# A change to a kernel

A Trainium2 kernel in raw Bass. Each change is traced through the code before it is run; then its result is given, and at the end why.

## The inputs

From the reference program:

~~~python
kernel_name = 'mk_gnn_resnorm_d4_gnn_r8_53d14e'
~~~

The reference program's inputs, by name, type and shape:

~~~text
x: float32 [12500, 64]
src: int32 [200000]
dst: int32 [200000]
edge_attr_32: float32 [200000, 32]
edge_type_32: int32 [200000]
L0_gnn_W1_l: float32 [64, 64]
L0_gnn_b1: float32 [64]
L0_gnn_W1_r: float32 [64, 64]
L0_gnn_W2_l: float32 [64, 64]
L0_gnn_b2: float32 [64]
L0_gnn_W2_r: float32 [64, 64]
L2_gnn_relation_emb: float32 [32, 64]
L2_gnn_W: float32 [128, 64]
L3_gnn_W1: float32 [96, 64]
L3_gnn_b1: float32 [64]
L3_gnn_W2: float32 [64, 64]
L3_gnn_b2: float32 [64]
~~~

## The kernel

This version passes the check below. Parts that the changes do not touch are left out, as marked.

~~~python
from contextlib import ExitStack
import concourse.bass as bass
from concourse import mybir
ALU = mybir.AluOpType
ACT = mybir.ActivationFunctionType
AX = mybir.AxisListType.X
F32 = mybir.dt.float32
I32 = mybir.dt.int32
P = 128
NODES = 12500
EDGES = 200000
D = 64
EA = 32
REL = 32
NB = 100
ROWS = P * NB
PAD_NODE = 98 * P
G = 7
J = 1568
JG = J // G
T = (P * J + 99 * (P - 1)) // P
TG = T // G
BIG = 1.0e30
# ... lines 24 to 26 left out
class Chain:
    def __init__(self, eng, sem):
        self.eng, self.sem, self.n, self.loop = eng, sem, 0, 0
    def inc(self, ins):
        ins.then_inc(self.sem, 1)
        self.n += 1
    def wait(self):
        self.eng.wait_ge(self.sem, self.loop + self.n)
    def link(self, ins):
        self.inc(ins)
        self.wait()
    def enter(self, i, steps):
        self.loop, self.steps, self.at = i * steps, steps, self.n
    def leave(self, trips):
        assert self.n - self.at == self.steps, (self.n - self.at, self.steps)
        self.loop = 0
        self.n = self.at + self.steps * trips
def build(nc, A, out, debug=None):
    with ExitStack() as ctx:
        def sb(name, shape, dt=F32):
            return ctx.enter_context(nc.sbuf_tensor(name, shape, dt))
        def sem(name):
            return ctx.enter_context(nc.semaphore(name))
        def dram(name, shape, dt=F32):
            return nc.dram_tensor(name, shape, dt, kind="Internal").ap()
        NA = NB * D
        nodes = [sb(f"nodes{i}", [P, NB * (D + 1) if i == 3 else NA]) for i in range(5)]
        far = {o: sb(f"far_{o}", [P, T], I32) for o in "ds"}
        loc = {o: sb(f"loc_{o}", [P, T]) for o in "ds"}
        rel = sb("rel", [P, T])
        tblk_sb = sb("tblk", [33, TG * 8], I32)
        tblk = {"d": tblk_sb[0:1, :], "s": tblk_sb[32:33, :]}
        ident = sb("ident", [P, P])
        before = sb("before", [P, P])
        ones = sb("ones", [P, P])
        iota_n = sb("iota_n", [P, P])
        small = sb("small", [P, 8])
        cnt = sb("cnt", [P, NB])
        base = sb("base", [P, NB])
# ... lines 66 to 73 stand in the diff
        table = [dram(f"table{i}", [ROWS, 96 if i >= 2 else D]) for i in range(4)]
        s_const = sem("s_const")
        s_dma = sem("s_dma")
        dma_n = [0]
        s_v = sem("s_v")
        vn = [0]
        s_nop = sem("s_nop")
        s_scat = [sem(f"s_scat{h}") for h in range(2)]
        s_st = [sem(f"s_st{h}") for h in range(2)]
        s_ea = [sem(f"s_ea{h}") for h in range(2)]
        s_rd = [sem(f"s_rd{h}") for h in range(2)]
        s_cp = [sem(f"s_cp{h}") for h in range(2)]
        s_ac = [sem(f"s_ac{h}") for h in range(2)]
        s_pe = sem("s_pe")
        pen = [0]
        n_sort = {"ac": 0, "scat": 0, "st": 0, "rd": 0, "ea": 0}
        def pool_wait(pool, s, v):
            pool.wait_ge(s, v)
            pool.sem_inc(s_nop, 1)
        with nc.Block() as block:
            @block.gpsimd
            def _(pool):
                nc.gpsimd.iota(iota_n[:], pattern=[[1, P]], base=0, channel_multiplier=0,
                               allow_small_or_imprecise_dtypes=True).then_inc(s_const, 1)
                nc.gpsimd.memset(ident[:], 0.0).then_inc(s_const, 1)
                nc.gpsimd.memset(before[:], 0.0).then_inc(s_const, 1)
                nc.gpsimd.memset(ones[:], 1.0).then_inc(s_const, 1)
# ... lines 101 to 108 left out
        def sort(o):
            W = 2 + EA if o == "d" else 3
# ... lines 111 to 115 left out
            blkF, mask, scan, pos = view(1, 0), view(1, 1), view(1, 2), view(1, 3)
# ... lines 117 to 125 left out
            stage = [M[h][:, 0:G * W].rearrange("p (g w) -> p g w", w=W) if W <= 13 else
# ... lines 127 to 133 left out
            with nc.Block() as block:
                NFILL = TG // 6 + 1
                @block.sync
                def _(sp):
                    sp.dma_start(nearI, near_in).then_inc(s_dma, 16)
                    sp.dma_start(farI, far_in).then_inc(s_dma, 16)
                    if o == "s":
                        sp.dma_start(relI, A["typ"]).then_inc(s_dma, 16)
# ... lines 142 to 151 left out
                def _(pool):
                    pool.wait_ge(s_v, v0 + 1)
                    nc.gpsimd.iota(iota_t, pattern=[[1, T]], base=0, channel_multiplier=0,
                                   allow_small_or_imprecise_dtypes=True).then_inc(s_pe, 1)
                @block.vector
                def _(dve):
                    c = Chain(dve, s_v)
                    c.n = vn[0]
                    fr = fillI.rearrange("p (t w) -> p t w", w=W)
# ... lines 161 to 281 left out
                def _(pool):
                    with pool.Fori(0, TR, 1) as i:
                        for h in range(2):
                            pool_wait(pool, s_st[h], st0 + i + 1)
                            for k in range(G):
                                pool.indirect_dma_start(rec[:, :], bass.IndirectOffsetOnAxis(nidx[h][:, k:k + 1], 0),
                                                        stage[h][:, k, :], None).then_inc(s_scat[h], 16)
                    for h in range(2):
                        pool.wait_ge(s_scat[h], sc0 + 16 * G * TR)
# ... lines 291 to 295 left out
            CT = 49
# ... lines 297 to 300 left out
                def _(sp):
                    with sp.Fori(0, T // CT // 2, 1) as i:
                        for h in range(2):
                            sp.wait_ge(s_cp[h], cp0[0] + i * (PW) + 1)
                            sp.dma_start(buf[h], rv[:, bass.ds((2 * i + h) * (CT * W), CT * W)]).then_inc(s_rd[h], 16)
# ... lines 306 to 322 left out
        acc = nodes[3][:, 0:NB * (D + 1)].rearrange("p (b w) -> p b w", w=D + 1)
        X, H, Y, Z = (nodes[i][:, 0:NA].rearrange("p (b w) -> p b w", w=D) for i in (0, 1, 2, 4))
# ... lines 325 to 327 left out
        bias = {n: sb(f"b_{n}", [P, D]) for n in ("b0a", "b0b", "b3a")}
# ... lines 329 to 334 left out
        def node_linear(inA, scale, inB, w, bias_ap, relu, dst):
            K = P if inB is not None else D
            base_n = lin_n[0]
            R = NB // 4
            with nc.Block() as block:
                @block.vector
                def _(dve):
# ... lines 342 to 356 left out
                    def finish(i):
# ... lines 358 to 360 left out
                        if bias_ap is not None:
                            ins = nc.vector.tensor_tensor(dst[:, b4, :], src, bias_ap.unsqueeze(1).to_broadcast([P, 4, D]), ALU.add)
                        else:
                            ins = nc.vector.tensor_copy(dst[:, b4, :], src)
# ... lines 365 to 373 left out
                def _(pe):
                    def blocks(i, first):
# ... lines 376 to 378 left out
                        for k in range(4):
                            last = nc.tensor.transpose(ps[0][:, k * P:(k + 1) * P], ct[:, k, :], ident[:])
# ... lines 381 to 384 left out
                        for k in range(4):
                            last = nc.tensor.matmul(ps[2][:, k * D:(k + 1) * D], ctT[0:K, k * P:(k + 1) * P], w,
# ... lines 387 to 392 left out
                def _(act):
                    def copy(i, first):
                        act.wait_ge(s_lt, base_n + i + 1)
                        if not first:
                            act.wait_ge(s_lm, base_n + i)
                        nc.scalar.copy(ctT[0:K, :], ps[0][0:K, :]).then_inc(s_la, 1)
                    copy(0, True)
                    with act.Fori(1, R, 1) as i:
                        copy(i, False)
            lin_n[0] += R
        def vector_steps(f):
            with nc.Block() as block:
                @block.vector
                def _(dve):
                    c = Chain(dve, s_v)
                    c.n = vn[0]
                    f(c)
                    vn[0] = c.n
        def bc(v):
            return v[:, :].unsqueeze(2).to_broadcast([P, NB, D])
        s_sq = sem("s_sq")
        sq_n = [0]
        def root(v, r):
            with nc.Block() as block:
                @block.scalar
                def _(act):
                    nc.scalar.activation(r[:], v[:], ACT.Sqrt).then_inc(s_sq, 1)
                @block.vector
                def _(dve):
                    dve.wait_ge(s_sq, sq_n[0] + 1)
                    c = Chain(dve, s_v)
                    c.n = vn[0]
                    c.link(nc.vector.tensor_scalar(r[:], r[:], 1e-30, None, ALU.max))
                    c.link(nc.vector.reciprocal(nv[2][:], r[:]))
                    c.link(nc.vector.tensor_tensor(nv[2][:], v[:], nv[2][:], ALU.mult))
                    c.link(nc.vector.tensor_tensor(r[:], r[:], nv[2][:], ALU.add))
                    c.link(nc.vector.tensor_scalar(r[:], r[:], 0.5, None, ALU.mult))
                    vn[0] = c.n
            sq_n[0] += 1
        def layernorm(a, b, dst):
# ... lines 433 to 439 left out
            def scale(c):
                c.link(nc.vector.reciprocal(nv[1][:], nv[1][:]))
                c.link(nc.vector.tensor_tensor(dst, a, bc(nv[1]), ALU.mult))
            vector_steps(moments)
            root(nv[0], nv[1])
            vector_steps(scale)
        def l2norm(a, b, dst):
            def squares(c):
                c.link(nc.vector.tensor_tensor(b, a, a, ALU.mult))
                c.link(nc.vector.tensor_reduce(nv[0][:], b, AX, ALU.add))
            def scale(c):
                c.link(nc.vector.tensor_scalar(nv[1][:], nv[1][:], EPS_L2, None, ALU.max))
                c.link(nc.vector.reciprocal(nv[1][:], nv[1][:]))
                c.link(nc.vector.tensor_tensor(dst, a, bc(nv[1]), ALU.mult))
            vector_steps(squares)
            root(nv[0], nv[1])
            vector_steps(scale)
        def store_table(tab, parts):
            with nc.Block() as block:
                @block.sync
                def _(sp):
                    tv = tab.rearrange("(p b) w -> p b w", p=P)
                    for src, lo, hi in parts:
                        sp.dma_start(tv[:, :, lo:hi], src).then_inc(s_dma, 16)
# ... lines 464 to 470 stand in the diff
        iota_b = iota_n[:, :].unsqueeze(1).to_broadcast([P, G, P])
        def tile_blocks(engine, o, g):
            return nc.values_load_multi_w_load_instructions(
                tblk[o][:, bass.ds(g * 8, G)], engines=[engine], min_val=0, max_val=NB - 1,
                skip_runtime_bounds_check_because="a tile's block is a count of buckets minus one")[1]
        def stage_indices(act, o, i, h, first):
            g = 2 * i + h
            if not first:
                act.wait_ge(s_grp, n_g[0] + 2 * i + h - 1)
            nc.scalar.copy(nidx[h][:], far[o][:, bass.ds(g * G, G)]).then_inc(s_ix[h], 1)
        def gather_rows(pool, s_ga, tab, i, h, stride, w):
            pool_wait(pool, s_ix[h], n_ix[0] + i + 1)
            for k in range(G):
                pool.indirect_dma_start(M[h][:, k * stride:k * stride + w], None, tab[:, :],
                                        bass.IndirectOffsetOnAxis(nidx[h][:, k:k + 1], 0)).then_inc(s_ga[h], 16)
        def onehot(dve, o, i, h, first):
            g = 2 * i + h
            if not first:
                dve.wait_ge(s_grp, n_g[0] + 2 * i + h - 1)
            near = loc[o][:, bass.ds(g * G, G)].unsqueeze(2).to_broadcast([P, G, P])
            nc.vector.tensor_tensor(S[h][:].rearrange("p (g n) -> p g n", g=G), iota_b, near,
                                    ALU.is_equal).then_inc(s_oh, 1)
        def add_tiles(dve, o, i, h, bank):
            g = 2 * i + h
            blk = tile_blocks(mybir.EngineType.DVE, o, g)
            dve.wait_ge(s_grp, n_g[0] + g + 1)
            for k in range(G):
                a = acc[:, bass.ds(blk[k], 1), :]
                nc.vector.tensor_tensor(a, a, bank[:, k * 65:(k + 1) * 65].unsqueeze(1), ALU.add).then_inc(s_add, 1)
                dve.wait_ge(s_add, (n_acc[0] + g) * G + k + 1)
            dve.sem_inc(s_acc, 1)
        def seg_pass(o, tab):
            s_ga = ga[n_pass[0]]
            with nc.Block() as block:
                @block.scalar
                def _(act):
                    for h in range(2):
                        stage_indices(act, o, 0, h, True)
                    with act.Fori(1, R, 1) as i:
                        for h in range(2):
                            stage_indices(act, o, i, h, False)
                @block.gpsimd
                def _(pool):
                    with pool.Fori(0, R, 1) as i:
                        for h in range(2):
                            gather_rows(pool, s_ga, tab, i, h, 65, D)
                    for h in range(2):
                        pool.wait_ge(s_ga[h], 16 * G * R)
                @block.vector
                def _(dve):
                    onehot(dve, o, 0, 0, True)
                    onehot(dve, o, 0, 1, True)
                    add_tiles(dve, o, 0, 0, ps[0])
                    with dve.Fori(1, R, 1) as i:
                        onehot(dve, o, i, 0, False)
                        add_tiles(dve, o, i - 1, 1, ps[1])
                        onehot(dve, o, i, 1, False)
                        add_tiles(dve, o, i, 0, ps[0])
                    add_tiles(dve, o, R - 1, 1, ps[1])
                @block.tensor
                def _(pe):
                    def group(i, h, first):
                        g = 2 * i + h
                        pe.wait_ge(s_oh, n_g[0] + g + 1)
                        if not first:
                            pe.wait_ge(s_acc, n_acc[0] + g - 1)
                        pe.wait_ge(s_ga[h], 16 * G * (i + 1))
                        for k in range(G):
                            last = nc.tensor.matmul(ps[h][:, k * 65:(k + 1) * 65], S[h][:, k * P:(k + 1) * P],
                                                    M[h][:, k * 65:(k + 1) * 65], start=True, stop=True)
                        last.then_inc(s_grp, 1)
# ... lines 542 to 557 left out
        with nc.Block() as block:
            @block.sync
            def _(sp):
                sp.dma_start(X, A["x"].rearrange("(b p) w -> p b w", p=P)).then_inc(s_dma, 16)
                for n in wts:
                    sp.dma_start(wts[n][:], A[n]).then_inc(s_dma, 16)
                for n in bias:
                    sp.dma_start(bias[n][:], A[n].partition_broadcast(P)).then_inc(s_dma, 16)
                sp.wait_ge(s_dma, dma_n[0] + 16 * (1 + len(wts) + len(bias)))
# ... lines 567 to 583 left out
        vector_steps(lambda c: c.link(nc.vector.tensor_tensor(Y, Y, X, ALU.add)))
        layernorm(Y, H, X)
        if debug != "l0":
            def l1_start(c):
                c.inc(nc.vector.tensor_copy(Y, X))
                c.inc(nc.vector.tensor_copy(H, X))
                c.link(nc.vector.tensor_tensor(Z, X, bc(dinv), ALU.mult))
                clear_acc(c)
            vector_steps(l1_start)
            for layer in range(3):
                store_table(table[layer % 2], [(Z, 0, D)])
                seg_pass("s", table[layer % 2])
                def l1_step(c):
                    c.link(nc.vector.tensor_tensor(acc[:, :, 0:D], acc[:, :, 0:D], bc(dinv), ALU.mult))
                    c.link(nc.vector.tensor_tensor(H, acc[:, :, 0:D], H, ALU.add))
                def l1_next(c):
                    c.inc(nc.vector.tensor_tensor(Y, Y, H, ALU.add))
                    c.link(nc.vector.tensor_tensor(Z, H, bc(dinv), ALU.mult))
                    clear_acc(c)
                vector_steps(l1_step)
                l2norm(H, Z, H)
                vector_steps(l1_next)
            def l1_end(c):
# ... lines 607 to 770 stand in the diff
        with nc.Block() as block:
            @block.tensor
            def _(pe):
                nc.tensor.matmul(ps[0][0:D, 0:REL], wts["WT"][:, 0:D], wts["relT"][:], start=True, stop=True)
                nc.tensor.matmul(ps[0][0:D, REL:2 * REL], wts["WT"][:, D:2 * D], wts["relT"][:], start=True,
                                 stop=True).then_inc(s_pe, 1)
            @block.vector
            def _(dve):
                dve.wait_ge(s_pe, pen[0] + 1)
                nc.vector.tensor_copy(pq_w[:], ps[0][0:D, 0:2 * REL]).then_inc(s_v, 1)
                dve.wait_ge(s_v, vn[0] + 1)
        pen[0] += 1
        vn[0] += 1
# ... lines 784 to 800 stand in the diff
                c.link(nc.vector.tensor_tensor(Z, acc[:, :, 0:D], bc(nv[0]), ALU.mult))
                c.link(nc.vector.tensor_tensor(Y, Y, Z, ALU.add))
            vector_steps(hop_sum)
# ... lines 804 to 809 stand in the diff
        eb = [M[0][:, h * EW:(h + 1) * EW] for h in range(2)]
        eT, hT, uc = V[0], ST[1][0:D + 1, :], M[1][:, 0:G * D]
        q3 = {n: sem("s_m_" + n) for n in ("eb", "eb1", "st", "stc", "uc", "h", "hc", "m", "mc")}
        s_eb = [q3["eb"], q3["eb1"]]
        def edge_mlp_pass(U):
            q = q3
            rv = rec_d.rearrange("(p t) w -> p (t w)", p=P)
            WR = 2 + EA
            with nc.Block() as block:
                @block.sync
                def _(sp):
                    def load(i, h, first):
                        g = 2 * i + h
                        if not first:
                            sp.wait_ge(q["st"], g - 1)
                        sp.dma_start(eb[h], rv[:, bass.ds(g * (G * WR), G * WR)]).then_inc(s_eb[h], 16)
                    for h in range(2):
                        load(0, h, True)
                    with sp.Fori(1, R, 1) as i:
                        for h in range(2):
                            load(i, h, False)
                @block.vector
                def _(dve):
                    onehot(dve, "d", 0, 0, True)
                    onehot(dve, "d", 0, 1, True)
                    add_tiles(dve, "d", 0, 0, ps[7])
                    with dve.Fori(1, R, 1) as i:
                        onehot(dve, "d", i, 0, False)
                        add_tiles(dve, "d", i - 1, 1, ps[7])
                        onehot(dve, "d", i, 1, False)
                        add_tiles(dve, "d", i, 0, ps[7])
                    add_tiles(dve, "d", R - 1, 1, ps[7])
                @block.scalar
                def _(act):
                    def group(i, h, first):
                        g = 2 * i + h
                        blk = tile_blocks(mybir.EngineType.Activation, "d", g)
                        if not first:
                            act.wait_ge(q["h"], g)
                        for k in range(G):
                            nc.scalar.copy(uc[:, k * D:(k + 1) * D].unsqueeze(1),
                                           U[:, bass.ds(blk[k], 1), :]).then_inc(q["uc"], 1)
                        act.wait_ge(q["st"], g + 1)
                        nc.scalar.copy(ST[0][:, 0:512], ps[0][:, 0:512]).then_inc(q["stc"], 1)
                        nc.scalar.copy(ST[0][:, 512:G * P], ps[1][:, 0:G * P - 512]).then_inc(q["stc"], 1)
                        nc.scalar.copy(eT[0:EA, 0:512], ps[2][0:EA, 0:512]).then_inc(q["stc"], 1)
                        nc.scalar.copy(eT[0:EA, 512:G * P], ps[3][0:EA, 0:G * P - 512]).then_inc(q["stc"], 1)
# ... lines 857 to 862 left out
                        if not first:
                            act.wait_ge(s_grp, n_g[0] + g)
# ... lines 865 to 873 left out
                def _(pe):
                    def group(i, h, first):
# ... lines 876 to 883 left out
                        for k in range(G):
                            last = nc.tensor.transpose(ps[2 + k // 4][0:EA, (k % 4) * P:(k % 4 + 1) * P],
# ... lines 886 to 891 left out
                        for k in range(G):
# ... lines 893 to 895 left out
                            last = nc.tensor.matmul(o_ap, wts["w3b"][:], eT[0:EA, k * P:(k + 1) * P],
# ... lines 897 to 901 left out
                        for k in range(G):
                            last = nc.tensor.matmul(ps[6][:, k * D:(k + 1) * D], hT[:, k * P:(k + 1) * P],
# ... lines 904 to 908 left out
                        for k in range(G):
                            last = nc.tensor.matmul(ps[7][:, k * 65:(k + 1) * 65], S[h][:, k * P:(k + 1) * P],
# ... lines 911 to 932 left out
            def _(sp):
                sp.dma_start(out[0:97 * P, :].rearrange("(b p) w -> p b w", p=P), X[:, 0:97, :]).then_inc(s_dma, 16)
                sp.dma_start(out[97 * P:NODES, :], X[0:NODES - 97 * P, 97, :]).then_inc(s_dma, 16)
                sp.wait_ge(s_dma, dma_n[0] + 32)
# ... lines 937 to 970 left out
~~~

## The check

Each version is built for the chip and then run in the instruction-level simulator with its race detector on. The run must end, and the outputs must be finite and agree with the reference within bounds. A version can fail by a data race, a semaphore race, a deadlock, NaN or inf, wrong values, a read of memory that it has not written, or a refusal by the build. The simulator fills memory that was never written with NaN and refuses most reads of bytes that still belong to an earlier tile.

## Change 1, to the kernel above

~~~diff
--- before.py
+++ after.py
@@ -66,8 +66,12 @@
         S = [sb(f"S{h}", [P, G * P]) for h in range(2)]
         ST = [sb(f"ST{h}", [P, G * P]) for h in range(2)]
         M = [sb(f"M{h}", [P, G * 96]) for h in range(2)]
+        spare = [nodes[0][:, k * (G * P):(k + 1) * (G * P)] for k in range(7)]
+        S4 = [S[0][:], S[1][:], spare[0], spare[1]]
+        ST4 = [ST[0][:], ST[1][:], spare[2], spare[3]]
+        M4 = [M[0][:], M[1][:], spare[4][:, 0:G * 96], spare[5][:, 0:G * 96]]
         M2 = [sb(f"M2{h}", [P, G * 65]) for h in range(2)]
-        nidx = [sb(f"nidx{h}", [P, G], I32) for h in range(2)]
+        nidx = [sb(f"nidx{h}", [P, G], I32) for h in range(4)]
         ps = [ctx.enter_context(nc.psum_tensor(f"ps{i}", [P, 512], F32)) for i in range(8)]
         rec_d = dram("rec_d", [P * T, 2 + EA])
         rec_s = dram("rec_s", [P * T, 3])
@@ -464,7 +468,7 @@
                     sp.wait_ge(s_dma, dma_n[0] + 16 * len(parts))
             dma_n[0] += 16 * len(parts)
         s_ix = [sem(f"s_ix{h}") for h in range(2)]
-        ga = [[sem(f"s_ga{n}_{h}") for h in range(2)] for n in range(7)]
+        ga = [[sem(f"s_ga{n}_{h}") for h in range(2)] for n in range(5)]
         s_oh, s_grp, s_acc, s_add = sem("s_oh"), sem("s_grp"), sem("s_acc"), sem("s_add")
         n_ix, n_pass, n_g, n_acc = [0], [0], [0], [0]
         R = TG // 2
@@ -607,164 +611,227 @@
                 c.link(nc.vector.scalar_tensor_tensor(out=Y, in0=Y, scalar=0.25, in1=X, op0=ALU.mult, op1=ALU.add))
             vector_steps(l1_end)
             layernorm(Y, H, X)
-        V = [sb(f"V{h}", [P, G * P]) for h in range(1)] * 2
+        V = [sb("V0", [P, G * P])[:], spare[6]]
         ty = sb("ty", [P, G * REL])
-        sc = sb("sc", [P, G])
-        ex = sb("ex", [P, G])
+        sc = [sb(f"sc{h}", [P, G]) for h in range(2)]
         mt = sb("mt", [P, G])
-        mn = sb("mn", [P, G])
-        fac = sb("fac", [P, 2 * G])
-        mx = sb("mx", [P, NB])
-        s_at = {n: sem("s_at_" + n) for n in ("st", "stc", "pe", "neg", "v", "vt", "mt", "me", "arg", "ex", "w", "agg",
-                                              "d", "f", "own", "done")}
-        n_at = [0]
-        OWN = 11 + 5 * G
-        def attention_pass(tab, PQ):
-            s_ga = ga[n_pass[0]]
+        run = [sb(f"run{h}", [P, G + 1]) for h in range(2)]
+        fac = [sb(f"fac{h}", [P, G]) for h in range(2)]
+        fresh = far["d"][:].bitcast(F32)
+        s_at = {n: sem("s_at_" + n) for n in ("st", "stc", "p", "mask", "v", "vt", "max", "me", "arg", "ex", "w", "agg",
+                                              "fac", "own", "acc")}
+        n_at = [0, 0]
+        SL = 4
+        ga4 = [[sem(f"s_gb{n}_{h}") for h in range(SL)] for n in range(2)]
+        s_ix4 = [sem(f"s_iy{h}") for h in range(SL)]
+        def need(eng, s, v):
+            if not isinstance(v, int) or v > 0:
+                eng.wait_ge(s, v)
+        def schedule(eng, step, extra, enter=None, leave=None):
+            for t in range(2):
+                step(t, t % SL, t // SL)
+            LOOPS = (TG - 2) // SL - 1
+            with eng.Fori(0, LOOPS, 1) as i:
+                if enter:
+                    enter(i)
+                for u in range(SL):
+                    step(i * SL + (2 + u), (2 + u) % SL, i + (2 + u) // SL)
+            if leave:
+                leave(LOOPS)
+            for t in range(2 + SL * LOOPS, TG + extra):
+                step(t, t % SL, t // SL)
+        def there(t, lo=0, hi=TG):
+            return not isinstance(t, int) or lo <= t < hi
+        def attention_pass(hop, tab, Pn):
+            s_ga = ga4[hop]
             q = s_at
-            b0 = n_at[0]
+            b0, own0 = n_at
+            ix0 = [hop * len(range(u, TG, SL)) for u in range(SL)]
             with nc.Block() as block:
                 @block.gpsimd
                 def _(pool):
-                    with pool.Fori(0, R, 1) as i:
-                        for h in range(2):
-                            gather_rows(pool, s_ga, tab, i, h, 96, 96)
-                    for h in range(2):
-                        pool.wait_ge(s_ga[h], 16 * G * R)
+                    def step(t, u, turn):
+                        pool_wait(pool, s_ix4[u], ix0[u] + turn + 1)
+                        for k in range(G):
+                            pool.indirect_dma_start(M4[u][:, k * 96:(k + 1) * 96], None, tab[:, :],
+                                                    bass.IndirectOffsetOnAxis(nidx[u][:, k:k + 1], 0)
+                                                    ).then_inc(s_ga[u], 16)
+                    schedule(pool, step, 0)
+                    for u in range(SL):
+                        pool.wait_ge(s_ga[u], 16 * G * len(range(u, TG, SL)))
                 @block.scalar
                 def _(act):
-                    def group(i, h, first):
-                        g = 2 * i + h
-                        act.wait_ge(s_oh, n_g[0] + g + 1)
-                        if not (first and h == 0):
-                            act.wait_ge(q["vt"], b0 + g)
-                        nc.scalar.activation(V[h][:], S[h][:], ACT.Copy, bias=-BIG, scale=BIG).then_inc(q["neg"], 1)
-                        act.wait_ge(q["st"], b0 + g + 1)
-                        nc.scalar.copy(ST[h][:, 0:512], ps[0][:, 0:512]).then_inc(q["stc"], 1)
-                        nc.scalar.copy(ST[h][:, 512:G * P], ps[1][:, 0:G * P - 512]).then_inc(q["stc"], 1)
-                        act.wait_ge(q["arg"], b0 + g + 1)
-                        nc.scalar.activation(ex[:], sc[:], ACT.Exp).then_inc(q["ex"], 1)
-                        act.wait_ge(q["d"], b0 + g + 1)
-                        nc.scalar.activation(fac[:], fac[:], ACT.Exp).then_inc(q["f"], 1)
-                    for h in range(2):
-                        stage_indices(act, "s", 0, h, True)
-                    for h in range(2):
-                        group(0, h, True)
-                    with act.Fori(1, R, 1) as i:
-                        for h in range(2):
-                            stage_indices(act, "s", i, h, False)
-                            group(i, h, False)
+                    def stage(g, u):
+                        need(act, q["w"], b0 + g - SL + 1 if not isinstance(g, int) or g >= SL else 0)
+                        nc.scalar.copy(nidx[u][:], far["s"][:, bass.ds(g * G, G)]).then_inc(s_ix4[u], 1)
+                    def step(t, u, turn):
+                        v = (u + 3) % SL
+                        w = (u + 1) % SL
+                        if there(t + 1):
+                            act.wait_ge(q["st"], b0 + t + 2)
+                            nc.scalar.copy(ST4[w][:, 0:512], ps[0][:, 0:512]).then_inc(q["stc"], 1)
+                            nc.scalar.copy(ST4[w][:, 512:G * P], ps[1][:, 0:G * P - 512]).then_inc(q["stc"], 1)
+                            act.wait_ge(s_oh, n_g[0] + t + 2)
+                            if there(t - 1):
+                                act.wait_ge(q["vt"], b0 + t)
+                            nc.scalar.activation(V[w % 2], S4[w], ACT.Copy, bias=-BIG,
+                                                 scale=BIG).then_inc(q["mask"], 1)
+                        if there(t - 1):
+                            act.wait_ge(q["max"], b0 + t)
+                            nc.scalar.activation(fac[v % 2][:], fac[v % 2][:], ACT.Exp).then_inc(q["fac"], 1)
+                            act.wait_ge(q["arg"], b0 + t)
+                            if there(t - 3):
+                                act.wait_ge(s_grp, n_g[0] + t - 2)
+                            Wv = M2[v % 2][:, 0:G * 65].rearrange("p (g w) -> p g w", w=65)
+                            nc.scalar.activation(Wv[:, :, D], sc[v % 2][:], ACT.Exp).then_inc(q["ex"], 1)
+                            act.wait_ge(q["ex"], b0 + t)
+                            for k in range(G):
+                                ins = nc.scalar.activation(Wv[:, k, 0:D], M4[v][:, k * 96:k * 96 + D], ACT.Copy,
+                                                           scale=Wv[:, k, D:D + 1])
+                            ins.then_inc(q["w"], 1)
+                            if there(t + 3):
+                                stage(t + 3, v)
+                    def stage_first(act):
+                        act.wait_ge(q["st"], b0 + 1)
+                        nc.scalar.copy(ST4[0][:, 0:512], ps[0][:, 0:512]).then_inc(q["stc"], 1)
+                        nc.scalar.copy(ST4[0][:, 512:G * P], ps[1][:, 0:G * P - 512]).then_inc(q["stc"], 1)
+                        act.wait_ge(s_oh, n_g[0] + 1)
+                        nc.scalar.activation(V[0], S4[0], ACT.Copy, bias=-BIG, scale=BIG).then_inc(q["mask"], 1)
+                    for g in range(3):
+                        stage(g, g)
+                    stage_first(act)
+                    schedule(act, step, 1)
                 @block.tensor
                 def _(pe):
-                    def group(i, h, first):
-                        g = 2 * i + h
-                        blk = tile_blocks(mybir.EngineType.PE, "s", g)
+                    def turn_onehots(g, u):
                         pe.wait_ge(s_oh, n_g[0] + g + 1)
-                        if not (first and h == 0):
-                            pe.wait_ge(q["stc"], 2 * (b0 + g))
+                        need(pe, q["stc"], 2 * (b0 + g))
                         for k in range(G):
                             last = nc.tensor.transpose(ps[k // 4][:, (k % 4) * P:(k % 4 + 1) * P],
-                                                       S[h][:, k * P:(k + 1) * P], ident[:])
+                                                       S4[u][:, k * P:(k + 1) * P], ident[:])
                         last.then_inc(q["st"], 1)
+                    def near_part(g, u):
+                        blk = tile_blocks(mybir.EngineType.PE, "s", g)
                         pe.wait_ge(q["stc"], 2 * (b0 + g + 1))
-                        if not (first and h == 0):
-                            pe.wait_ge(q["arg"], b0 + g)
+                        if there(g - 2):
+                            pe.wait_ge(q["v"], b0 + g - 1)
                         for k in range(G):
-                            last = nc.tensor.matmul(ps[4][:, k * REL:(k + 1) * REL], ST[h][:, k * P:(k + 1) * P],
-                                                    PQ[:, bass.ds(blk[k], 1), 0:REL], start=True, stop=True)
-                        last.then_inc(q["pe"], 1)
-                        pe.wait_ge(q["v"], b0 + g + 1)
-                        for k in range(G):
-                            last = nc.tensor.transpose(ps[2 + k // 4][:, (k % 4) * P:(k % 4 + 1) * P],
-                                                       V[h][:, k * P:(k + 1) * P], ident[:])
-                        last.then_inc(q["vt"], 1)
-                        pe.wait_ge(q["mt"], b0 + g + 1)
-                        for k in range(G):
-                            last = nc.tensor.matmul(ps[4][:, 256 + k:257 + k], ST[h][:, k * P:(k + 1) * P],
-                                                    mt[:, k:k + 1], start=True, stop=True)
-                        last.then_inc(q["me"], 1)
-                        pe.wait_ge(q["w"], b0 + g + 1)
-                        for k in range(G):
-                            last = nc.tensor.matmul(ps[5][:, k * 65:(k + 1) * 65], S[h][:, k * P:(k + 1) * P],
-                                                    M2[h][:, k * 65:(k + 1) * 65], start=True, stop=True)
-                        last.then_inc(s_grp, 1)
-                    for h in range(2):
-                        group(0, h, True)
-                    with pe.Fori(1, R, 1) as i:
-                        for h in range(2):
-                            group(i, h, False)
+                            last = nc.tensor.matmul(ps[4 + u % 2][:, k * REL:(k + 1) * REL], ST4[u][:, k * P:(k + 1) * P],
+                                                    Pn[:, bass.ds(blk[k], 1), 0:REL], start=True, stop=True)
+                        last.then_inc(q["p"], 1)
+                    def step(t, u, turn):
+                        v, w = (u + 3) % SL, (u + 1) % SL
+                        if there(t + 1):
+                            turn_onehots(t + 1, w)
+                        if there(t - 1):
+                            pe.wait_ge(q["max"], b0 + t)
+                            for k in range(G):
+                                last = nc.tensor.matmul(ps[4 + v % 2][:, 256 + k:257 + k], ST4[v][:, k * P:(k + 1) * P],
+                                                        run[v % 2][:, k + 1:k + 2], start=True, stop=True)
+                            last.then_inc(q["me"], 1)
+                        if there(t + 1):
+                            near_part(t + 1, w)
+                        if there(t):
+                            pe.wait_ge(q["v"], b0 + t + 1)
+                            for k in range(G):
+                                last = nc.tensor.transpose(ps[2 + k // 4][:, (k % 4) * P:(k % 4 + 1) * P],
+                                                           V[u % 2][:, k * P:(k + 1) * P], ident[:])
+                            last.then_inc(q["vt"], 1)
+                        if there(t - 1):
+                            pe.wait_ge(q["w"], b0 + t)
+                            if there(t - 3):
+                                pe.wait_ge(q["acc"], b0 + t - 2)
+                            for k in range(G):
+                                last = nc.tensor.matmul(ps[6 + v % 2][:, k * 65:(k + 1) * 65],
+                                                        S4[v][:, k * P:(k + 1) * P],
+                                                        M2[v % 2][:, k * 65:(k + 1) * 65], start=True, stop=True)
+                            last.then_inc(s_grp, 1)
+                    turn_onehots(0, 0)
+                    near_part(0, 0)
+                    schedule(pe, step, 1)
                 @block.vector
                 def _(dve):
                     c = Chain(dve, q["own"])
-                    own0 = b0 * OWN
-                    def group(i, h, first):
-                        g = 2 * i + h
-                        c.loop, c.n = own0 + g * OWN, 0
-                        blk = tile_blocks(mybir.EngineType.DVE, "s", g)
-                        Mv = M[h][:, 0:G * 96].rearrange("p (g w) -> p g w", w=96)
+                    c.n = own0
+                    def onehot4(g, u):
+                        if there(g - SL):
+                            dve.wait_ge(s_grp, n_g[0] + g - SL + 1)
+                            dve.wait_ge(q["mask"], b0 + g - SL + 1)
+                        near = loc["s"][:, bass.ds(g * G, G)].unsqueeze(2).to_broadcast([P, G, P])
+                        nc.vector.tensor_tensor(S4[u].rearrange("p (g n) -> p g n", g=G), iota_b, near,
+                                                ALU.is_equal).then_inc(s_oh, 1)
+                    def scores(g, u, turn):
+                        Mv = M4[u].rearrange("p (g w) -> p g w", w=96)
                         tv = ty[:].rearrange("p (g r) -> p g r", r=REL)
-                        Wv = M2[h][:, 0:G * 65].rearrange("p (g w) -> p g w", w=65)
+                        uv = V2[:].rearrange("p (g r) -> p g r", r=REL)
                         one = [P, G, REL]
-                        col = bass.ds(g * G, G)
-                        c.link(nc.vector.tensor_tensor(tv, iota_n[:, 0:REL].unsqueeze(1).to_broadcast(one),
-                                                       rel[:, col].unsqueeze(2).to_broadcast(one), ALU.is_equal))
-                        dve.wait_ge(s_ga[h], 16 * G * (i + 1))
-                        dve.wait_ge(q["pe"], b0 + g + 1)
-                        u = V2[:, 0:G * REL].rearrange("p (g r) -> p g r", r=REL)
-                        c.link(nc.vector.tensor_tensor(u, Mv[:, :, D:D + REL],
-                                                       ps[4][:, 0:G * REL].rearrange("p (g r) -> p g r", r=REL), ALU.add))
-                        c.link(nc.vector.tensor_tensor(u, u, tv, ALU.mult))
-                        c.link(nc.vector.tensor_reduce(sc[:], u, AX, ALU.add))
-                        c.link(nc.vector.scalar_tensor_tensor(out=sc[:], in0=sc[:], scalar=0.2, in1=sc[:],
+                        c.inc(nc.vector.tensor_tensor(tv, iota_n[:, 0:REL].unsqueeze(1).to_broadcast(one),
+                                                      rel[:, bass.ds(g * G, G)].unsqueeze(2).to_broadcast(one),
+                                                      ALU.is_equal))
+                        dve.wait_ge(s_ga[u], 16 * G * (turn + 1))
+                        dve.wait_ge(q["p"], b0 + g + 1)
+                        c.link(nc.vector.tensor_tensor(uv, Mv[:, :, D:D + REL],
+                                                       ps[4 + u % 2][:, 0:G * REL].rearrange("p (g r) -> p g r", r=REL),
+                                                       ALU.add))
+                        c.link(nc.vector.tensor_tensor(uv, uv, tv, ALU.mult))
+                        s1 = sc[u % 2]
+                        if there(g - 2):
+                            dve.wait_ge(q["ex"], b0 + g - 1)
+                        c.link(nc.vector.tensor_reduce(s1[:], uv, AX, ALU.add))
+                        c.link(nc.vector.scalar_tensor_tensor(out=s1[:], in0=s1[:], scalar=0.2, in1=s1[:],
                                                               op0=ALU.mult, op1=ALU.max))
-                        dve.wait_ge(q["neg"], b0 + g + 1)
-                        Vv = V[h][:].rearrange("p (g n) -> p g n", n=P)
-                        nc.vector.tensor_tensor(Vv, Vv, sc[:].unsqueeze(2).to_broadcast([P, G, P]),
+                        dve.wait_ge(q["mask"], b0 + g + 1)
+                        Vv = V[u % 2].rearrange("p (g n) -> p g n", n=P)
+                        nc.vector.tensor_tensor(Vv, Vv, s1[:].unsqueeze(2).to_broadcast([P, G, P]),
                                                 ALU.add).then_inc(q["v"], 1)
+                    def maxima(g, u):
+                        new, old = run[u % 2], run[1 - u % 2]
                         dve.wait_ge(q["vt"], b0 + g + 1)
+                        c.inc(nc.vector.tensor_copy(new[:, 0:1], old[:, G:G + 1]))
                         c.inc(nc.vector.tensor_reduce(mt[:, 0:4], ps[2][:, 0:512].rearrange("p (g n) -> p g n", n=P),
                                                       AX, ALU.max))
                         c.link(nc.vector.tensor_reduce(mt[:, 4:G], ps[3][:, 0:3 * P].rearrange("p (g n) -> p g n", n=P),
                                                        AX, ALU.max))
-                        dve.sem_inc(q["mt"], 1)
+                        fr = fresh[:, bass.ds(g * G, G)]
+                        c.link(nc.vector.tensor_tensor_scan(new[:, 1:G + 1], fr, mt[:], new[:, 0:1], ALU.add, ALU.max))
+                        if there(g - 2):
+                            dve.wait_ge(q["acc"], b0 + g - 1)
+                        c.link(nc.vector.tensor_tensor(fac[u % 2][:], new[:, 0:G], fr, ALU.add))
+                        nc.vector.tensor_tensor(fac[u % 2][:], fac[u % 2][:], new[:, 1:G + 1],
+                                                ALU.subtract).then_inc(q["max"], 1)
+                    def exponents(g, u):
+                        s1 = sc[u % 2]
                         dve.wait_ge(q["me"], b0 + g + 1)
-                        c.link(nc.vector.tensor_tensor(sc[:], sc[:], ps[4][:, 256:256 + G], ALU.subtract))
-                        nc.vector.tensor_scalar(sc[:], sc[:], 0.0, None, ALU.min).then_inc(q["arg"], 1)
-                        for k in range(G):
-                            m = mx[:, bass.ds(blk[k], 1)]
-                            c.inc(nc.vector.tensor_scalar(fac[:, k:k + 1], m, 0.0, None, ALU.add))
-                            c.link(nc.vector.tensor_tensor(mn[:, k:k + 1], m, mt[:, k:k + 1], ALU.max))
-                            c.link(nc.vector.tensor_scalar(m, mn[:, k:k + 1], 0.0, None, ALU.add))
-                        c.link(nc.vector.tensor_tensor(fac[:, 0:G], fac[:, 0:G], mn[:], ALU.subtract))
-                        c.link(nc.vector.tensor_tensor(fac[:, G:2 * G], mt[:], mn[:], ALU.subtract))
-                        dve.sem_inc(q["d"], 1)
-                        dve.wait_ge(q["ex"], b0 + g + 1)
-                        c.inc(nc.vector.tensor_copy(Wv[:, :, D], ex[:]))
-                        nc.vector.tensor_tensor(Wv[:, :, 0:D], Mv[:, :, 0:D],
-                                                ex[:].unsqueeze(2).to_broadcast([P, G, D]), ALU.mult).then_inc(q["w"], 1)
-                        c.wait()
-                        dve.wait_ge(q["w"], b0 + g + 1)
-                        dve.sem_inc(q["done"], 1)
-                        dve.wait_ge(q["f"], b0 + g + 1)
+                        if there(g + 2):
+                            dve.wait_ge(q["p"], b0 + g + 3)
+                        c.link(nc.vector.tensor_tensor(s1[:], s1[:], ps[4 + u % 2][:, 256:256 + G],
+                                                       ALU.subtract))
+                        nc.vector.tensor_scalar(s1[:], s1[:], 0.0, None, ALU.min).then_inc(q["arg"], 1)
+                    def accumulate(g, u):
+                        blk = tile_blocks(mybir.EngineType.DVE, "s", g)
+                        dve.wait_ge(q["fac"], b0 + g + 1)
                         dve.wait_ge(s_grp, n_g[0] + g + 1)
                         for k in range(G):
                             a = acc[:, bass.ds(blk[k], 1), :]
-                            w = ps[5][:, k * 65:(k + 1) * 65].unsqueeze(1)
-                            c.link(nc.vector.tensor_scalar(a, a, fac[:, k:k + 1], None, ALU.mult))
-                            c.link(nc.vector.scalar_tensor_tensor(out=a, in0=w, scalar=fac[:, G + k:G + k + 1], in1=a,
-                                                                  op0=ALU.mult, op1=ALU.add))
-                        assert c.n == OWN, c.n
-                    onehot(dve, "s", 0, 0, True)
-                    onehot(dve, "s", 0, 1, True)
-                    group(0, 0, True)
-                    with dve.Fori(1, R, 1) as i:
-                        onehot(dve, "s", i, 0, False)
-                        group(i - 1, 1, False)
-                        onehot(dve, "s", i, 1, False)
-                        group(i, 0, False)
-                    group(R - 1, 1, False)
-            n_ix[0] += R
-            n_pass[0] += 1
+                            c.link(nc.vector.scalar_tensor_tensor(
+                                out=a, in0=a, scalar=fac[u % 2][:, k:k + 1],
+                                in1=ps[6 + u % 2][:, k * 65:(k + 1) * 65].unsqueeze(1), op0=ALU.mult, op1=ALU.add))
+                        dve.sem_inc(q["acc"], 1)
+                    def step(t, u, turn):
+                        if there(t + 1):
+                            onehot4(t + 1, (u + 1) % SL)
+                        if there(t - 1):
+                            maxima(t - 1, (u + 3) % SL)
+                        if there(t):
+                            scores(t, u, turn)
+                        if there(t - 1):
+                            exponents(t - 1, (u + 3) % SL)
+                        if there(t - 2):
+                            accumulate(t - 2, (u + 2) % SL)
+                    steps = SL * (1 + 4 + 3 + 2 + 1 + G)
+                    onehot4(0, 0)
+                    schedule(dve, step, 2, lambda i: c.enter(i, steps), lambda n: c.leave(n))
+                    n_at[1] = c.n
             n_g[0] += TG
             n_at[0] += TG
         V2 = sb("V2", [P, G * REL])
@@ -784,17 +851,36 @@
         def l2_start(c):
             c.inc(nc.vector.tensor_copy(Y, X))
             c.inc(nc.vector.tensor_copy(H, X))
-            c.wait()
+            row = nodes[4][0:1, 0:T]
+            c.link(nc.vector.tensor_copy(row.rearrange("p (g w) -> p g w", w=G),
+                                         tblk["s"].rearrange("p (g w) -> p g w", w=8)[:, :, 0:G]))
+            c.link(nc.vector.tensor_tensor(nodes[4][0:1, T + 1:2 * T], row[:, 1:T], row[:, 0:T - 1], ALU.not_equal))
+            c.link(nc.vector.memset(nodes[4][0:1, T:T + 1], 1.0))
         vector_steps(l2_start)
+        with nc.Block() as block:
+            CH = 476
+            @block.tensor
+            def _(pe):
+                for n, k in enumerate(range(0, T, CH)):
+                    w = min(CH, T - k)
+                    nc.tensor.matmul(ps[n][:, 0:w], ones[0:1, :], nodes[4][0:1, T + k:T + k + w], start=True,
+                                     stop=True).then_inc(s_pe, 1)
+            @block.vector
+            def _(dve):
+                for n, k in enumerate(range(0, T, CH)):
+                    w = min(CH, T - k)
+                    dve.wait_ge(s_pe, pen[0] + n + 1)
+                    nc.vector.tensor_scalar(fresh[:, k:k + w], ps[n][:, 0:w], -BIG, None, ALU.mult)
+        pen[0] += 4
         for hop in range(2):
             node_linear(Y, None, None, pq_w[:], None, False, Z)
             t2 = table[2 + hop]
             store_table(t2, [(Y, 0, D), (Z[:, :, REL:2 * REL], D, D + REL)])
             def hop_start(c):
                 clear_acc(c)
-                c.link(nc.vector.memset(mx[:], -BIG))
+                c.link(nc.vector.memset(run[1][:], -BIG))
             vector_steps(hop_start)
-            attention_pass(t2, Z)
+            attention_pass(hop, t2, Z)
             def hop_sum(c):
                 c.link(nc.vector.tensor_scalar(nv[0][:, :], acc[:, :, D], 1e-30, None, ALU.max))
                 c.link(nc.vector.reciprocal(nv[0][:], nv[0][:]))
@@ -804,6 +890,12 @@
             l2norm(Y, Z, Y)
             vector_steps(lambda c: c.link(nc.vector.scalar_tensor_tensor(out=H, in0=H, scalar=0.5, in1=Y, op0=ALU.mult,
                                                                          op1=ALU.add)))
+        with nc.Block() as block:
+            @block.sync
+            def _(sp):
+                sp.dma_start(X, table[2].rearrange("(p b) w -> p b w", p=P)[:, :, 0:D]).then_inc(s_dma, 16)
+                sp.wait_ge(s_dma, dma_n[0] + 16)
+        dma_n[0] += 16
         vector_steps(lambda c: c.link(nc.vector.tensor_tensor(Y, X, H, ALU.add)))
         layernorm(Y, H, X)
         EW = G * (2 + EA)
~~~

### Trace

1. The diff in order, changes only.
   - Buffers: `spare` is seven slices of `nodes[0]` (X). `S4`, `ST4` and `M4` are four slots each, and `nidx` goes from 2 to 4.
   - `ga` goes from 7 pairs to 5.
   - `V` becomes two buffers. `sc`, `run` and `fac` are doubled. `ex`, `mn` and `mx` go. `fresh` is `far["d"]` bitcast. New semaphores are `ga4` and `s_ix4`.
   - `attention_pass` becomes a software pipeline, with `schedule` on Pool, ACT, PE and DVE. It uses banks ps[0..7].
   - `l2_start` builds a row in `nodes[4]`, and a PE/DVE block broadcasts it into `fresh`.
   - The hops initialise `run[1]`, and X is reloaded from `table[2]`.

2. Sizes. T = (200704 + 12573) // 128 = 1666, TG = 238, and the seven spares take 6272 of X's 6400 columns. `LOOPS` = 236 // 4 - 1 = 58. `schedule` therefore runs t = 0, 1, then 2..233 in the loop, then 234 to 237 + extra. In the loop the slot is (2+u) % 4 and the turn is i + (2+u)//4, which match t % 4 and t // 4. The space does not grow, and the sems net +7 on a few dozen.

3. Does losing X hurt? `l2_start` copies X into Y and H first. Hop 0 stores Y, equal to X, in `table[2]` columns 0:64, while hop 1 writes `table[3]`. The reload uses the same `(p b)` layout and waits for its 16 increments. X is restored before `Y = X + H`.

4. The fresh row. `row` is 238 x 7 = 1666 values converted from `tblk["s"]`. Columns T+1..2T-1 hold the comparison and column T gets 1.0, each step linked. Chunks of 476, 476, 476 and 238 make four matmuls, with K = 1 on partition 0 for both operands, and `pen` rises by 4. DVE waits for each and writes disjoint parts of `fresh`. Those writes carry no increment, and the code of the block's end that follows them is not printed. No printed later line reads `far["d"]` as indices; part of `edge_mlp_pass` is left out.

5. DVE chain count. Per tile, scores contribute 1 + 4, maxima 2 + 3, exponents 1 and accumulate 7, which is 18. The constant is 1+4+3+2+1+7 = 18, times 4 = 72 per trip, so `leave` holds.

6. Do the banks collide? `near_part(g)` writes ps[4+g%2] after `q["v"]` reaches b0+g-1, so scores(g-2) has read the bank. `exponents(g)` reads column 256 of that bank only after `q["p"]` reaches b0+g+3, so near_part(g+2) is past it. The V transposes into ps[2] and ps[3] wait for `q["v"]` of tile t, which DVE posts after maxima(t-1) has read those banks. Banks 6 and 7 are held by `q["acc"]`. These orders hold.

7. Are small buffers reused too early? `run[g%2]` is read by PE for tile g-2, and exponents(g-2) waited for `q["me"]` before maxima(g). `sc` waits for `q["ex"]`, and `M2` waits for `s_grp`. `S4[u]` waits for both `s_grp` and `q["mask"]` of tile g-4. These close as well.

8. The index staging on ACT needs a run by hand. Before the pipeline stands `for g in range(3): stage(g, g)`, which stages tiles 0, 1 and 2 in slots 0, 1 and 2. Further calls come only from `if there(t + 3): stage(t + 3, v)`, indented inside the body of `if there(t - 1):`.
   - t = 0: `there(-1)` takes an int, 0 <= -1 is false, and the whole body is skipped. No stage.
   - t = 1: `there(0)` is true, so stage(4, 0), after `q["w"]` >= b0+1, which tile 0 has just posted.
   - t = 2: stage(5, 1), first step of the loop.
   - t = 3: stage(6, 2).
   - t = 4: stage(7, 3).

   Which call stages tile 3? It would need t = 0, and that one is skipped. Nothing printed increments `s_ix4[3]` before stage(7, 3).

9. The consumer side in hop 0. Pool at t = 3 executes `pool_wait(pool, s_ix4[u], ix0[u] + turn + 1)` with u = 3, ix0 = 0, turn = 0, so it waits for `s_iy3` >= 1. The value is 0. The gathers of tile 3 are not issued, and `s_ga[3]` stays 0.

10. Could ACT reach stage(7, 3) regardless? In its step 4 ACT must first pass `act.wait_ge(q["max"], b0 + t)`, that is `q["max"]` >= 4, posted by maxima(3). DVE runs maxima(3) in its step 4, after its step 3, where scores(3) holds `dve.wait_ge(s_ga[u], 16 * G * (turn + 1))`, so `s_ga[3]` >= 112. That comes only from Pool's tile 3 gathers. The `q["st"]`, `s_oh` and `q["vt"]` waits that open ACT's step 4 cannot help; `s_oh` for tile 5 is itself posted in DVE's step 4, behind scores(3).

11. The cycle is: Pool waits for `s_iy3` from ACT; ACT waits for DVE's step 4; DVE waits for `s_ga[3]` from Pool. No other engine increments `s_iy3` or `s_ga[3]`. A stale count cannot rescue it: this is the first use of both semaphores, which are new names used only in this pass. PE waits behind DVE for `q["v"]` of tile 3.

12. Is anything earlier certain? Tiles 0 to 2 have indices staged and gathered, and their buffers are ordered by the waits of steps 6 and 7. The `fresh` writes of step 4 are at most a possible race. The missing staging of tile 3 happens on every schedule, in the first attention pass. The forecast is that the run stops there, with Pool, ACT, DVE and PE waiting for ever.

Verdict before the run: it deadlocks (chance of passing: 3 in 100).

### Result

The version deadlocked.

~~~text
DeadlockException: Deadlock detected!
simulate(): machine quiescent with 19 timeline(s) still parked — deadlock:
  Core 0: DVE waits for PL, PL waits for ACT, ACT waits for DVE.
  The program has branches, so an instruction said to be still to come may never run.
  Core 0: DVE is stuck at I-6776 (EventSemaphore, just before kernel.py:773): s_gb0_3 (Sem157) is 0 and must be >= 112. PL I-5007 (DMACopy, kernel.py:656) would add 16, but comes 2 instructions after I-5004, where PL is stuck; 13 more instructions would add to it.
  Core 0: PL is stuck at I-5004 (EventSemaphore, just before kernel.py:656): s_iy3 (Sem165) is 0 and must be >= 1. ACT I-5310 (TensorCop
~~~

## Trying a fix

Steps 8 to 11 found this: `s_gb0_3`, 0 against 112, and `s_iy3`, 0 against 1, are tile 3's missing gathers and staging; the cut ACT line fits. Slot 3 starts free, so the opening loop can stage it; `stage(4, 0)` at t = 1 then follows on.

~~~diff
--- before.py
+++ after.py
@@ -698,5 +698,5 @@
                         act.wait_ge(s_oh, n_g[0] + 1)
                         nc.scalar.activation(V[0], S4[0], ACT.Copy, bias=-BIG, scale=BIG).then_inc(q["mask"], 1)
-                    for g in range(3):
+                    for g in range(SL):
                         stage(g, g)
                     stage_first(act)
~~~

The opening loop stages tiles 0 to 3 and steps 1 to 234 stage tiles 4 to 237, each once, so every `s_iy` count matches its turn. Tile 3 needs no `q["w"]` wait, and in hop 1 Pool has finished the first pass's gathers. No space is added. The pipeline behind tile 3 has not run yet, and the `fresh` writes still carry no increment. Those are the remaining risks. Chance of passing: 82 in 100.

The patched version passed the check.

The run confirms that `for g in range(SL):` cures the deadlock and that both attention passes then end with values within bounds; the patched version was not run on a chip. The added call waits for nothing, so no overlap and no part of the change is given up. Moving `if there(t + 3): stage(t + 3, v)` out of `if there(t - 1):` is another place to mend, since t = 0 would then stage tile 3. That form was not run.

## Why change 1 failed

The deciding rule comes from the code: a wait cannot be met when an increment it needs comes only after something that itself depends on that wait. Before the change, ACT called `stage_indices` for both halves of trip 0 and again in each later trip, under no guard, so every tile had its indices staged.

A chip would hang too (not run). The Trainium skill's page "Debugging Trainium Hangs" lists unsatisfiable semaphore waits among the usual causes of a kernel hang.

The trace in hindsight. The forecast before the first run was right. Step 8 decided it with its calls for t = 0, 1 and 4, and step 9 gave Pool's wait.

Step 11 is false in "ACT waits for DVE's step 4". By the code ACT stops earlier, in its own step 3, at `act.wait_ge(q["arg"], b0 + t)`, because exponents(2) stands after scores(3) in DVE's step 3. The wait for `q["max"]` >= 4 named in step 10 is real but never reached. The cycle stands either way. Step 1 is inexact in two places that do not bear on the deadlock: `run` is new, not doubled, and `s_at` also gets new semaphores, such as `mask` and `max`.

The recount gives T = 1666, TG = 238, 58 trips, 72 chain increments per trip and 112 for the gathers, as traced.

Step 4 noted that the `fresh` writes carry no increment and that the code of the block's end is not printed. The patched version keeps those lines and passed, so the check reports no race there.

To carry over. When a software pipeline is deepened, list which call stages each of the first tiles, prologue and guarded steps together. A guard meant for another part of the step can skip the call that one tile depends on.
